# A change to a kernel

A Trainium2 kernel in Tile. Each change is traced through the code before it is run; then its result is given, and at the end why.

## The inputs

From the reference program:

~~~python
kernel_name = 'mk_adj_resnorm_d2_adj_256_068f74'
~~~

The reference program's inputs, by name, type and shape:

~~~text
x: float32 [2708, 256]
adj: float32 [2708, 2708]
L0_gnn_W1: float32 [64, 256]
L0_gnn_W2: float32 [64, 64]
L0_gnn_W3: float32 [64, 256]
L0_gnn_U1: float32 [2, 256, 256]
L0_gnn_U2: float32 [2, 256, 256]
L0_gnn_ln_g: float32 [256]
L0_gnn_ln_b: float32 [256]
L1_gnn_W: float32 [4, 256, 64]
L1_gnn_a: float32 [4, 128, 1]
~~~

## The kernel

This version passes the check below. Parts that the changes do not touch are left out, as marked.

~~~python
from contextlib import ExitStack
import concourse.bass as bass
import concourse.tile as tile
from concourse import mybir
from concourse.masks import make_identity
from concourse._compat import with_exitstack
F32 = mybir.dt.float32
BF16 = mybir.dt.bfloat16
I32 = mybir.dt.int32
AF = mybir.ActivationFunctionType
ALU = mybir.AluOpType
AX = mybir.AxisListType
PSUM = bass.MemoryType.PSUM
P = 128
TOP_P = 0.9
LN_EPS = 1e-5
NEG_SLOPE = 0.2
CHUNK = 512
CHUNKS_0, SORTED_0 = 16, 56
CHUNKS_1, SORTED_1 = 28, 48
SEGS = 7
GUESS = (-15.51493, 1.904322, -0.01908268)
STEP = (0.8376, 6.606, 0.9177, 3.68, 3.28)
JUMP = (0.665, 13.0, 0.2)
NARROW = 26.0
SPEND_FIRST, SPEND_0 = 4, (2, 2, 2, 2, 2, 1)
SPEND_BETWEEN, SPEND_1 = 6, (5, 5, 4, 5, 5, 4)
HELD = 8
LN2 = 0.6931471805599453
Z_LOW, Z_HIGH = 1e-25, 1e30
@with_exitstack
def kernel_body(
    ctx: ExitStack,
    tc: tile.TileContext,
    x: bass.AP,
    adj: bass.AP,
    adjT: bass.AP,
    w1T: bass.AP,
    w2T: bass.AP,
    w3T: bass.AP,
    u1T: bass.AP,
    u2T: bass.AP,
    ln_g: bass.AP,
    ln_b: bass.AP,
    gat_w: bass.AP,
    gat_a: bass.AP,
    out: bass.AP,
):
    nc = tc.nc
    N, D = x.shape
    DA = w1T.shape[1]
    STEPS = u1T.shape[0]
    H, _, FO = gat_w.shape
    DC = D // P
    NT = (N + P - 1) // P
    rows = [P] * 16 + [110] * 6
    assert sum(rows) == N and len(rows) == NT
    off = [sum(rows[:t]) for t in range(NT + 1)]
    chunks = [(c, min(CHUNK, N - c)) for c in range(0, N, CHUNK)]
    groups = []
    for t in range(NT):
        if groups and len(groups[-1]) < 4 and rows[groups[-1][0]] == rows[t]:
            groups[-1].append(t)
        else:
            groups.append([t])
    assert STEPS == 2 and DC == 2 and DA == 64 and H * FO == D
    const = ctx.enter_context(tc.tile_pool(name="const", bufs=1))
    small = ctx.enter_context(tc.tile_pool(name="small", bufs=4))
    def by_tile(dst, src, nt0=0, nt1=NT):
        t = nt0
        while t < nt1:
            u = t
            while u < nt1 and rows[u] == rows[t]:
                u += 1
            nc.sync.dma_start(
                dst[: rows[t], t - nt0 : u - nt0, :],
                src[off[t] : off[u]].rearrange("(t p) d -> p t d", p=rows[t]),
            )
            t = u
    xe = const.tile([P, NT, D + 1], F32, name="xe")
    nc.gpsimd.memset(xe[:, :, D : D + 1], 1.0)
    wx = const.tile([P, DC, D + 2 * H], F32, name="wx")
    ident = const.tile([P, P], F32, name="ident")
    make_identity(nc, ident)
    offdiag = const.tile([P, P], F32, name="offdiag")
    nc.vector.tensor_scalar(offdiag, ident, -1.0, 1.0, op0=ALU.mult, op1=ALU.add)
    minus_half = const.tile([P, 1], F32, name="minus_half")
    nc.gpsimd.memset(minus_half, -0.5)
    bad = const.tile([1, 1], I32, name="bad")
    def load_x():
        step = 4
        for t0 in range(0, NT, step):
            by_tile(xe[:, t0:, 0:D], x, t0, min(t0 + step, NT))
    def layernorm(dst, src, m):
        st = small.tile([P, 6], F32, name="ln_st")
        nc.vector.bn_stats(st[:m], src)
        mv = small.tile([P, 2], F32, name="ln_mv")
        nc.vector.bn_aggr(mv[:m], st[:m])
        ve = small.tile([P, 1], F32, name="ln_ve")
        nc.gpsimd.tensor_scalar(ve[:m], mv[:m, 1:2], LN_EPS, None, op0=ALU.add)
        rs = small.tile([P, 1], F32, name="ln_rs")
        nc.gpsimd.tensor_tensor(rs[:m], ve[:m], minus_half[:m], op=ALU.pow)
        nc.vector.tensor_scalar(
            dst, src, mv[:m, 0:1], rs[:m], op0=ALU.subtract, op1=ALU.mult
        )
    def weigh(acc, e, m, value, pool, ps, copies, between=None):
        def turned(n):
            grp = groups[n]
            tr = ps.tile([P, 4, P], F32, name="tr")
            for q, t in enumerate(grp):
                nc.tensor.transpose(
                    tr[: rows[t], q, :m], e[:m, off[t] : off[t + 1]], ident[:m, :m]
                )
            eT = pool.tile([P, 4, P], F32, name="eT")
            copy = copies[n % len(copies)]
            k = rows[grp[0]]
            copy(eT[:k, : len(grp), :m], tr[:k, : len(grp), :m])
            return eT
        ahead = turned(0)
        for n, grp in enumerate(groups):
            eT = ahead
            if n + 1 < len(groups):
                ahead = turned(n + 1)
            for q, t in enumerate(grp):
                nc.tensor.matmul(
                    acc, eT[: rows[t], q, :m], value(t),
                    start=(t == 0), stop=(t == NT - 1),
                )
            if between:
                between(n)
    def general_layer0():
        with ExitStack() as l0:
            rowp = l0.enter_context(tc.tile_pool(name="rowp", bufs=2))
            w0 = l0.enter_context(tc.tile_pool(name="w0", bufs=1))
            w1_sb = w0.tile([P, DC, DA], F32, name="w1_sb")
            w3_sb = w0.tile([P, DC, DA], F32, name="w3_sb")
            w2_sb = w0.tile([P, DA], F32, name="w2_sb")
            u_sb = w0.tile([P, STEPS, 2, DC, D], F32, name="u_sb")
            g_sb = w0.tile([P, D], F32, name="g_sb")
            b_sb = w0.tile([P, D], F32, name="b_sb")
            load_x()
            nc.scalar.dma_start(w1_sb, w1T.rearrange("(c p) e -> p c e", p=P))
            nc.scalar.dma_start(w3_sb, w3T.rearrange("(c p) e -> p c e", p=P))
            for s in range(STEPS):
                nc.scalar.dma_start(w2_sb[s * DA : (s + 1) * DA, :], w2T)
            for s in range(STEPS):
# ... lines 147 to 150 left out
            NB = 24
            halves = w0.tile([P, NB], F32, name="halves")
            for k in range(NB):
                nc.gpsimd.memset(halves[:, k : k + 1], 2.0 ** (-k))
            keep = l0.enter_context(tc.tile_pool(name="keep", bufs=1))
            ep = l0.enter_context(tc.tile_pool(name="ep", bufs=2))
            wk = l0.enter_context(tc.tile_pool(name="wk", bufs=1))
            tpp = l0.enter_context(tc.tile_pool(name="tpp", bufs=4))
            adjp = l0.enter_context(tc.tile_pool(name="adjp", bufs=2))
            ps_lg = l0.enter_context(tc.tile_pool(name="ps_lg", bufs=2, space=PSUM))
            ps_tr = l0.enter_context(tc.tile_pool(name="ps_tr", bufs=2, space=PSUM))
            ps_ac = l0.enter_context(tc.tile_pool(name="ps_ac", bufs=2, space=PSUM))
            ps_sm = l0.enter_context(tc.tile_pool(name="ps_sm", bufs=2, space=PSUM))
            qT = keep.tile([P, N], F32, name="qT")
            kT = keep.tile([P, N], F32, name="kT")
            xf1 = keep.tile([P, NT, D], F32, name="xf1")
            xa1 = keep.tile([P, NT, D], F32, name="xa1")
            rinv = keep.tile([P, NT], F32, name="rinv")
            def project(s, t, src):
                m = rows[t]
                lo, hi = s * DA, (s + 1) * DA
                tp = ps_sm.tile([P, DC, P], F32, name="sm")
                for c in range(DC):
                    nc.tensor.transpose(tp[:, c, :m], src[:m, c * P : (c + 1) * P], ident[:m, :m])
                xT = rowp.tile([P, DC, P], F32, name="xT")
                nc.scalar.copy(xT[:, :, :m], tp[:, :, :m])
                pj = ps_sm.tile([P, 3, P], F32, name="sm")
                for n, w in enumerate((w1_sb, w3_sb)):
                    for c in range(DC):
                        nc.tensor.matmul(
                            pj[lo:hi, n, :m], w[:, c, :], xT[:, c, :m],
                            start=(c == 0), stop=(c == DC - 1),
                        )
                h1 = rowp.tile([P, P], F32, name="h1")
                nc.scalar.copy(h1[lo:hi, :m], pj[lo:hi, 0, :m])
                nc.scalar.copy(kT[lo:hi, off[t] : off[t + 1]], pj[lo:hi, 1, :m])
                nc.tensor.matmul(
                    pj[lo:hi, 2, :m], w2_sb[lo:hi, :], h1[lo:hi, :m], start=True, stop=True
                )
                nc.scalar.copy(qT[lo:hi, off[t] : off[t + 1]], pj[lo:hi, 2, :m])
            def scores(s, t):
                m = rows[t]
                lo, hi = s * DA, (s + 1) * DA
                e = ep.tile([P, N], F32, name="e")
                for c0, w in chunks:
                    lg = ps_lg.tile([P, CHUNK], F32, name="lg")
                    nc.tensor.matmul(
                        lg[:m, :w], qT[lo:hi, off[t] : off[t + 1]], kT[lo:hi, c0 : c0 + w],
                        start=True, stop=True,
                    )
                    nc.scalar.copy(e[:m, c0 : c0 + w], lg[:m, :w])
                nmx = small.tile([P, 1], F32, name="nmx")
                nc.vector.tensor_reduce(nmx[:m], e[:m], axis=AX.X, op=ALU.max, negate=True)
                z = small.tile([P, 1], F32, name="z")
                nc.scalar.activation(e[:m], e[:m], AF.Exp, bias=nmx[:m], accum_out=z[:m])
                tau = small.tile([P, 1], F32, name="tau")
                nc.vector.tensor_scalar(tau[:m], z[:m], TOP_P, None, op0=ALU.mult)
                return e, tau
            def top_p(t, e, tau):
                m = rows[t]
                cand = small.tile([P, 1], F32, name="cand")
                mass = small.tile([P, 1], F32, name="mass")
                hit = small.tile([P, 1], F32, name="hit")
                nc.vector.memset(cand, 2.0 ** (-15 + 8))
                def evaluate():
                    scr = wk.tile([P, N], F32, name="scr")
                    nc.vector.scalar_tensor_tensor(
                        scr[:m], e[:m], cand[:m], e[:m],
                        op0=ALU.is_ge, op1=ALU.mult, accum_out=mass[:m],
                    )
                jumps = [8, 4, 2, 1]
                for k, j in enumerate(jumps):
                    evaluate()
                    nxt = jumps[k + 1] if k + 1 < len(jumps) else 0
                    up, down = 2.0 ** nxt, 2.0 ** (nxt - j)
                    nc.vector.tensor_scalar(
# ... lines 227 to 231 left out
                bits = small.tile([P, NB], F32, name="bits")
                nc.vector.tensor_scalar(bits[:m], halves[:m], cand[:m], None, op0=ALU.mult)
                nc.vector.tensor_add(cand[:m], cand[:m], bits[:m, 1:2])
                for k in range(1, NB):
# ... lines 236 to 250 left out
                same = wk.tile([P, N], BF16, name="same")
                n_same = small.tile([P, 1], F32, name="n_same")
                nc.vector.tensor_scalar(
                    same[:m], e[:m], theta[:m], None,
                    op0=ALU.is_equal, op1=ALU.add, accum_out=n_same[:m],
                )
                ntheta = small.tile([P, 1], F32, name="ntheta")
                nc.vector.tensor_scalar(ntheta[:m], theta[:m], -1.0, None, op0=ALU.mult)
                rth = small.tile([P, 1], F32, name="rth")
                nc.vector.reciprocal(rth[:m], theta[:m])
                above = small.tile([P, 1], F32, name="above")
# ... lines 262 to 264 left out
                need = small.tile([P, 1], F32, name="need")
# ... lines 266 to 268 left out
                count = wk.tile([P, N], F32, name="scr")
# ... lines 270 to 279 left out
                rden = small.tile([P, 1], F32, name="rden")
                nc.vector.reciprocal(rden[:m], mass[:m])
                return rden
            def attend(t, e, rden, cur, dst):
                m = rows[t]
                ac = ps_ac.tile([P, CHUNK], F32, name="ac")
                weigh(ac[:m, :D], e, m, lambda j: cur[: rows[j], j, 0:D],
                      tpp, ps_tr, [nc.scalar.copy])
                nc.scalar.activation(dst, ac[:m, :D], AF.Copy, scale=rden[:m])
            def walk(s, t, dst):
                m = rows[t]
                blk = adjp.tile([P, NT, P], F32, name="blk")
                by_tile(blk[:, :, :m], adjT[:, off[t] : off[t + 1]])
                cur, w = (xe, D + 1) if s == 0 else (xf1, D)
                ac = ps_ac.tile([P, CHUNK], F32, name="ac")
                for j in range(NT):
                    nc.tensor.matmul(
                        ac[:m, :w], blk[: rows[j], j, :m], cur[: rows[j], j, 0:w],
                        start=(j == 0), stop=(j == NT - 1),
                    )
                r = rinv[:m, t : t + 1]
                if s == 0:
                    rsum = small.tile([P, 1], F32, name="rsum")
                    nc.vector.tensor_scalar(rsum[:m], ac[:m, D : D + 1], 1.0, None, op0=ALU.add)
                    nc.vector.reciprocal(r, rsum[:m])
                own = rowp.tile([P, D], F32, name="own")
                nc.vector.tensor_add(own[:m], ac[:m, :D], cur[:m, t, 0:D])
                nc.vector.tensor_scalar(dst, own[:m], r, None, op0=ALU.mult)
            def finish(t, xf2, xa2):
                m = rows[t]
                terms = (xf1[:m, t, :], xa1[:m, t, :], xf2[:m], xa2[:m])
                yT = rowp.tile([P, STEPS * 2 * DC, P], F32, name="yT")
                for n in range(STEPS):
                    tp = ps_sm.tile([P, 2 * DC, P], F32, name="sm")
                    for k in range(2):
                        for c in range(DC):
                            nc.tensor.transpose(
                                tp[:, k * DC + c, :m],
                                terms[2 * n + k][:, c * P : (c + 1) * P], ident[:m, :m],
                            )
                    nc.scalar.copy(yT[:, 2 * DC * n : 2 * DC * (n + 1), :m], tp[:, :, :m])
                zp = ps_ac.tile([P, CHUNK], F32, name="ac")
                us = u_sb.rearrange("p s k c e -> p (s k c) e")
                for n in range(STEPS * 2 * DC):
                    nc.tensor.matmul(
                        zp[:m, :D], yT[:, n, :m], us[:, n, :],
                        start=(n == 0), stop=(n == STEPS * 2 * DC - 1),
                    )
                xt = xe[:m, t, 0:D]
                hh = rowp.tile([P, D], F32, name="hh")
                nc.vector.tensor_add(hh[:m], zp[:m, :D], xt)
# ... lines 331 to 335 left out
            for t in range(NT):
                project(0, t, xe[:, t, 0:D])
            for s in range(STEPS):
                cur = xe if s == 0 else xa1
                ahead = scores(s, 0)
                for t in range(NT):
# ... lines 342 to 347 left out
                    else:
                        xf = rowp.tile([P, D], F32, name="xf2")
                        xa = rowp.tile([P, D], F32, name="xa2")
# ... lines 351 to 353 left out
                    if s == 0:
                        project(1, t, xa)
                    else:
                        finish(t, xf, xa)
    def fast_layer0():
        l0 = ExitStack()
        w0 = l0.enter_context(tc.tile_pool(name="w0", bufs=1))
        rowp = l0.enter_context(tc.tile_pool(name="rowp", bufs=2))
        keep = l0.enter_context(tc.tile_pool(name="keep", bufs=1))
        HN = N // 2
        HT = NT // 2
# ... lines 365 to 368 left out
        u_sb = w0.tile([P, 2, DC, STEPS, D], F32, name="u_sb")
        wq = w0.tile([P, DC, 2, DA], F32, name="wq")
        wk_sb = w0.tile([P, DC, 2, DA], F32, name="wk_sb")
        g_sb = w0.tile([P, D], F32, name="g_sb")
        b_sb = w0.tile([P, D], F32, name="b_sb")
# ... lines 374 to 381 left out
        def constant(name, value, width=1):
            c = w0.tile([P, width], F32, name=name)
            nc.gpsimd.memset(c, value)
            return c
# ... lines 386 to 390 left out
        place = w0.tile([P, 8], F32, name="place")
# ... lines 392 to 400 left out
        wants = w0.tile([P, NT, SEGS], F32, name="wants")
        haves = w0.tile([P, NT, SEGS], F32, name="haves")
        nc.gpsimd.memset(wants, 0.0)
        nc.gpsimd.memset(haves, 0.0)
        qT = keep.tile([P, N], F32, name="qT")
        yw = keep.tile([P, NT, D], F32, name="yw")
        ba = keep.tile([P, NT, D], F32, name="ba")
        rinv = keep.tile([P, NT], F32, name="rinv")
        dram = l0.enter_context(tc.tile_pool(name="dram", bufs=1, space=bass.MemoryType.DRAM))
        c1 = [dram.tile([P, D], F32, name=f"c1_{t}") for t in range(NT)]
        c2 = [dram.tile([P, D], F32, name=f"c2_{t}") for t in range(NT)]
        sortp = l0.enter_context(tc.tile_pool(name="sortp", bufs=1))
        heldp = l0.enter_context(tc.tile_pool(name="heldp", bufs=HELD))
        finp = l0.enter_context(tc.tile_pool(name="finp", bufs=2))
        ep = l0.enter_context(tc.tile_pool(name="ep", bufs=3))
        wk = l0.enter_context(tc.tile_pool(name="wk", bufs=1))
        kT = [wk.tile([P, HN], F32, name="junk"), keep.tile([P, HN], F32, name="kT1")]
        tpp = l0.enter_context(tc.tile_pool(name="tpp", bufs=3))
        adjp = l0.enter_context(tc.tile_pool(name="adjp", bufs=3))
        ps_lg = l0.enter_context(tc.tile_pool(name="ps_lg", bufs=2, space=PSUM))
        ps_tr = l0.enter_context(tc.tile_pool(name="ps_tr", bufs=2, space=PSUM))
        ps_at = l0.enter_context(tc.tile_pool(name="ps_at", bufs=1, space=PSUM))
        ps_wk = l0.enter_context(tc.tile_pool(name="ps_wk", bufs=1, space=PSUM))
        tmp = ep.tile([P, N], F32, name="e")
# ... lines 425 to 430 left out
        tr = ps_tr.tile([P, 4, P], F32, name="tr")
        for c in range(DC):
            nc.tensor.transpose(tr[:DA, c, :], w1_raw[:, c, :], ident)
        nc.vector.tensor_copy(w1_sb, tr[:DA, 0:DC, :])
        for c in range(DC):
            tr = ps_tr.tile([P, 4, P], F32, name="tr")
            nc.tensor.matmul(
                tr[:, 0, :], w1_sb[:, c, :], w2_sb.rearrange("p h e -> p (h e)"),
                start=True, stop=True,
            )
            nc.vector.tensor_copy(wq[:, c].rearrange("p h e -> p (h e)"), tr[:, 0, :])
        def project(s, t, xT, copy_q, copy_k):
            m = rows[t]
            c0 = off[t]
            pj = ps_tr.tile([P, 4, P], F32, name="tr")
            for n, w in enumerate((wq, wk_sb)):
                for c in range(DC):
                    nc.tensor.matmul(
                        pj[:, n, :m], w[:, c].rearrange("p h e -> p (h e)"), xT[:, c, :m],
                        start=(c == 0), stop=(c == DC - 1),
                    )
            copy_q(qT[:, c0 : c0 + m], pj[:, 0, :m])
            low = max(0, min(HN - c0, m))
            if low:
                copy_k(kT[s][0:DA, c0 : c0 + low], pj[0:DA, 1, :low])
            if low < m:
                copy_k(kT[s][DA:P, c0 + low - HN : c0 + m - HN], pj[DA:P, 1, low:m])
        def turn(src, m, tp, copy):
            xT = rowp.tile([P, DC, P], F32, name="xT")
            for c in range(DC):
                nc.tensor.transpose(
                    tp[:, c, :m], src[:m, c * P : (c + 1) * P], ident[:m, :m]
                )
            copy(xT[:, :, :m], tp[:, 0:DC, :m])
            return xT
        def scores(s, t):
            m = rows[t]
            cols = slice(off[t], off[t + 1])
            e = ep.tile([P, N], F32, name="e")
            halves = e.rearrange("p (h n) -> p h n", h=2)
            zp = small.tile([P, 3], F32, name="zp")
            for n, (c0, w) in enumerate(pieces):
                lg = ps_lg.tile([P, 2, CHUNK], F32, name="lg")
                for h in range(2):
                    part = slice(h * DA, (h + 1) * DA)
                    nc.tensor.matmul(
                        lg[:m, h, :w], qT[part, cols], kT[s][part, c0 : c0 + w],
                        start=True, stop=True,
# ... lines 479 to 488 left out
            tau = new("tau", m)
            nc.gpsimd.tensor_scalar(tau, z, TOP_P, None, op0=ALU.mult)
            return e, z, tau
        def new(name, m):
            return small.tile([P, 1], F32, name=name)[:m]
        def tally(t, e, rth, func, name):
            m = rows[t]
            acc = new(name, m)
            junk = wk.tile([P, HN], F32, name="junk").bitcast(BF16)
            nc.scalar.activation(
                junk[:m], e[:m], func, scale=rth, bias=minus1[:m], accum_out=acc
            )
            return acc
        def survey(t, e, z, tau):
# ... lines 503 to 524 left out
            nc.gpsimd.tensor_scalar(g, g, 1.0 + STEP[0], STEP[3], op0=ALU.add, op1=ALU.min)
            nc.gpsimd.tensor_scalar(g, g, STEP[2], None, op0=ALU.max)
            nc.gpsimd.tensor_tensor(g, g, power[:m], op=ALU.pow)
            nc.gpsimd.tensor_mul(rth1, rth, g)
# ... lines 529 to 533 left out
        def bound(t, e, z, tau, rth, sign, over):
# ... lines 535 to 544 left out
            nc.vector.tensor_scalar(g, g, inv, 1.0 + JUMP[0], op0=ALU.mult, op1=ALU.add)
            nc.vector.tensor_scalar(g, g, JUMP[2], None, op0=ALU.max)
            nc.vector.reciprocal(hi, rth)
            nc.vector.scalar_tensor_tensor(hi, hi, g, g, op0=ALU.mult, op1=ALU.mult)
# ... lines 549 to 551 left out
            scr = wk.tile([P, N], F32, name="scr")
# ... lines 553 to 558 left out
        def candidates(s, t, src):
            m = rows[t]
            size = -(-N // parts[s])
            cand = sortp.tile([P, CHUNKS_1, 8], F32, name="cand")[:m, : parts[s]]
            for n in range(parts[s]):
                if n == parts[s] // 2:
                    yield
                nc.vector.max(cand[:, n, :], src[:m, n * size : min(N, (n + 1) * size)])
            return cand
        def settle(s, t, e, cand, tau):
# ... lines 569 to 573 left out
            work = sortp.tile([P, CHUNKS_1 * 8], F32, name="work")[:m, : parts[s] * 8]
            top = sortp.tile([P, SORTED_0], F32, name="top")[:m, :want]
            for k in range(0, want, 8):
                nc.vector.max(top[:, k : k + 8], work if k else flat)
                if k + 8 < want:
                    nc.vector.match_replace(work, top[:, k : k + 8], work if k else flat, 0.0)
            sums = sortp.tile([P, SORTED_0], F32, name="sums")[:m, :want]
            nc.vector.tensor_tensor_scan(sums, top, top, 0.0, op0=ALU.add, op1=ALU.max)
# ... lines 582 to 587 left out
            nc.vector.tensor_scalar(
                sums, top, nxt, None, op0=ALU.is_gt, op1=ALU.add, accum_out=above
            )
            key = e
            if s:
                yield
                need = new("need", m)
                upto = small.tile([P, SEGS], F32, name="upto")[:m]
# ... lines 596 to 598 left out
                )
                nc.vector.tensor_scalar(work, flat, nxt, None, op0=ALU.is_equal)
                nc.vector.tensor_reduce(
                    haves[:m, t], work.rearrange("p (s k) -> p s k", s=SEGS),
# ... lines 603 to 607 left out
                nc.vector.tensor_sub(upto, haves[:m, t], upto)
                nc.vector.tensor_scalar(wants[:m, t], upto, need, None, op0=ALU.add)
                few = sortp.tile([P, SEGS, 8], F32, name="few")[:m]
                none = sortp.tile([P, SEGS, 8], F32, name="none")[:m]
# ... lines 612 to 614 left out
                )
                nc.vector.tensor_scalar(none, few, -1.0, None, op0=ALU.add)
                nc.vector.scalar_tensor_tensor(
                    few, few, nxt, none, op0=ALU.mult, op1=ALU.add
                )
                yield
                key = wk.tile([P, N], F32, name="scr")
# ... lines 622 to 631 left out
        def search(s, t):
            e, z, tau = yield from scores(s, t)
            if s:
                seen = yield from survey(t, e, z, tau)
                src, rest = bound(t, e, z, tau, *seen)
            else:
                src, rest = e, tau
            yield
            cand = yield from candidates(s, t, src)
            yield
            ready[t] = e, (yield from settle(s, t, e, cand, rest))
        def walks():
            queue = [
                (s, t, j0, j1)
                for s in range(STEPS) for t in range(NT) for j0, j1 in ((0, HT), (HT, NT))
            ]
            def load(s, t, j0, j1):
                m = rows[t]
                blk = adjp.tile([P, NT - HT, P], F32, name="blk")
                by_tile(blk[:, :, :m], adjT[:, off[t] : off[t + 1]], j0, j1)
                return blk
            ahead = load(*queue[0])
            for n, (s, t, j0, j1) in enumerate(queue):
                m = rows[t]
                cur, w = (xe, D + 1) if s == 0 else (yw, D)
                while s and unfinished:
                    yield True
                blk = ahead
                if n + 1 < len(queue):
                    ahead = load(*queue[n + 1])
                if j0 == 0:
                    ac = ps_wk.tile([P, CHUNK], F32, name="walk")
                    if s:
                        ca, cb = (finp.tile([P, D], F32, name=k) for k in ("ca", "cb"))
                        nc.sync.dma_start(ca[:m], c1[t][:m])
                        nc.sync.dma_start(cb[:m], c2[t][:m])
                for j in range(j0, j1):
                    nc.tensor.matmul(
                        ac[:m, :w], blk[: rows[j], j - j0, :m], cur[: rows[j], j, 0:w],
                        start=(j == 0), stop=(j == NT - 1),
                    )
                    if j == NT - 1:
                        doing.append(after_walk0(t, ac) if s == 0 else finish(t, ac, ca, cb))
                        next(doing[-1])
                    yield j == NT - 1
        def after_walk0(t, ac):
            m = rows[t]
            unfinished.add(t)
            xf = rowp.tile([P, D + 1], F32, name="xf")
            nc.vector.tensor_add(xf[:m], ac[:m, : D + 1], xe[:m, t, :])
            nc.vector.reciprocal(rinv[:m, t : t + 1], xf[:m, D : D + 1])
            yield
            tp = ps_tr.tile([P, 4, P], F32, name="tr")
            xT = turn(xf, m, tp, nc.scalar.copy)
            yield
            terms1(t, xT)
            unfinished.remove(t)
        def after_attention0(t, xa):
            yield
            tp = ps_tr.tile([P, 4, P], F32, name="tr")
            xT = turn(xa, rows[t], tp, nc.scalar.copy)
            yield
            project(1, t, xT, nc.scalar.copy, nc.scalar.copy)
            yield
            terms2(t, xT)
        def terms1(t, xT):
            m = rows[t]
            cy = ps_tr.tile([P, 4, P], F32, name="tr").rearrange("p a b -> p (a b)")
            for c in range(DC):
                nc.tensor.matmul(
                    cy[:m], xT[:, c, :m], u_sb[:, 0, c].rearrange("p s e -> p (s e)"),
                    start=(c == 0), stop=(c == DC - 1),
                )
            r = rinv[:m, t : t + 1]
            cs = rowp.tile([P, D], F32, name="cs")
            nc.scalar.activation(cs[:m], cy[:m, 0:D], AF.Copy, scale=r)
            nc.scalar.activation(yw[:m, t, :], cy[:m, D : 2 * D], AF.Copy, scale=r)
            own = rowp.tile([P, D], F32, name="own")
            nc.gpsimd.tensor_scalar(own[:m], yw[:m, t, :], r, None, op0=ALU.mult)
            nc.gpsimd.tensor_add(cs[:m], cs[:m], own[:m])
            nc.gpsimd.tensor_add(cs[:m], cs[:m], xe[:m, t, 0:D])
            nc.gpsimd.dma_start(c1[t][:m], cs[:m])
        def terms2(t, xT):
            m = rows[t]
            cy = ps_tr.tile([P, 4, P], F32, name="tr").rearrange("p a b -> p (a b)")
            for c in range(DC):
                nc.tensor.matmul(
                    cy[:m], xT[:, c, :m], u_sb[:, 1, c].rearrange("p s e -> p (s e)"),
                    start=(c == 0), stop=(c == DC - 1),
                )
            cs = rowp.tile([P, D], F32, name="cs")
            nc.scalar.copy(cs[:m], cy[:m, 0:D])
            nc.scalar.copy(ba[:m, t, :], cy[:m, D : 2 * D])
            nc.gpsimd.dma_start(c2[t][:m], cs[:m])
        def finish(t, ac, ca, cb):
            m = rows[t]
            xt = xe[:m, t, 0:D]
            xw = rowp.tile([P, D], F32, name="xw")[:m]
            nc.scalar.activation(xw, ac[:m, :D], AF.Copy, scale=rinv[:m, t : t + 1])
            yield
            while t not in held:
                yield
            hh = heldp.tile([P, D], F32, name="hh", bufs=4)[:m]
            nc.gpsimd.tensor_add(ca[:m], ca[:m], cb[:m])
            nc.gpsimd.tensor_add(ca[:m], ca[:m], held.pop(t)[:m])
            nc.gpsimd.tensor_add(hh, ca[:m], xw)
            yield
            for last in range(2):
                st, mv = small.tile([P, 6], F32, name="ln_st")[:m], small.tile([P, 2], F32, name="ln_mv")[:m]
                nc.vector.bn_stats(st, hh)
                nc.vector.bn_aggr(mv, st)
                yield
                yield
                ve, rs = new("ln_ve", m), new("ln_rs", m)
                nc.gpsimd.tensor_scalar(ve, mv[:, 1:2], LN_EPS, None, op0=ALU.add)
                nc.gpsimd.tensor_tensor(rs, ve, minus_half[:m], op=ALU.pow)
                yield
                yield
                nc.vector.tensor_scalar(
                    xt if last else hh, hh, mv[:, 0:1], rs, op0=ALU.subtract, op1=ALU.mult
                )
                yield
                yield
                if not last:
                    nc.gpsimd.tensor_mul(hh, hh, g_sb[:m])
                    nc.gpsimd.tensor_add(hh, hh, b_sb[:m])
                    nc.gpsimd.tensor_add(hh, hh, xt)
                    yield
                    yield
        going, doing, unfinished = [], [], set()
        ready, held = {}, {}
        stream = walks()
        owed = [0]
        def advance(parts):
            for g in list(parts):
                if next(g, parts) is parts:
                    parts.remove(g)
        def slot(spend, begin=None):
            advance(going)
            if begin and begin[1] < NT:
                going.append(search(*begin))
                next(going[-1])
            advance(doing)
            owed[0] += spend
            while owed[0] > 0:
                owed[0] -= 1
                if next(stream, True):
                    break
        def step(s, cur, spend):
            for t in range(NT):
                m = rows[t]
                e, rden = ready.pop(t)
                ac = ps_at.tile([P, CHUNK], F32, name="att")
                def between(n):
                    last = n == len(groups) - 1
                    if last:
                        pool = heldp if s else rowp
                        xa = pool.tile([P, D], F32, name=f"xa{s}")
                        nc.scalar.activation(xa[:m], ac[:m, :D], AF.Copy, scale=rden)
                        if s:
                            held[t] = xa
                        else:
                            doing.append(after_attention0(t, xa))
                    slot(spend[n], (s, t + 3) if last else None)
                weigh(ac[:m, :D], e, m, lambda j: cur[: rows[j], j, 0:D],
                      tpp, ps_tr, [nc.scalar.copy], between)
        def layer1_weights():
            tmp = ep.tile([P, N], F32, name="e")
            wg = tmp[:, 0 : DC * D].rearrange("p (c h o) -> p c h o", c=DC, h=H)
            ga = tmp[:, DC * D : DC * D + 2 * D].rearrange("p (h o) -> p h o", h=H)
            pr = tmp[:, DC * D + 2 * D : DC * D + 3 * D].rearrange("p (h o) -> p h o", h=H)
            for c in range(DC):
                nc.scalar.dma_start(
                    wg[:, c], gat_w[:, c * P : (c + 1) * P, :].rearrange("h p o -> p h o")
                )
            nc.scalar.dma_start(
                ga.rearrange("p h o -> p (h o)"),
                gat_a.rearrange("h o u -> (h o u)").partition_broadcast(P),
            )
            for c in range(DC):
                nc.gpsimd.tensor_copy(wx[:, c, 0:D], wg[:, c].rearrange("p h o -> p (h o)"))
                for k in range(2):
                    lo = FO * (1 - k)
                    nc.vector.tensor_mul(pr, wg[:, c], ga[:, :, lo : lo + FO])
                    nc.vector.tensor_reduce(
                        wx[:, c, D + k * H : D + (k + 1) * H], pr, axis=AX.X, op=ALU.add
                    )
        for t in range(NT):
            tp = ps_lg.tile([P, 2, CHUNK], F32, name="lg")
            xT = turn(xe[:, t, 0:D], rows[t], tp[:, 0, :].rearrange("p (c m) -> p c m", m=P),
                      nc.scalar.copy if t % 2 else nc.vector.tensor_copy)
            project(0, t, xT, nc.scalar.copy, nc.vector.tensor_copy)
        slot(0, (0, 0))
        slot(0, (0, 1))
        for n in range(6):
            slot(SPEND_FIRST, (0, 2) if n == 5 else None)
        layer1_weights()
        step(0, xe, SPEND_0)
        while doing:
            slot(SPEND_BETWEEN)
        for t in range(3):
            for n in range(6):
                slot(SPEND_BETWEEN, None if n else (1, t))
                if t == 2:
                    break
        step(1, ba, SPEND_1)
        owed[0] = 0
        while doing:
            slot(NT)
        good = small.tile([P, 2, NT], F32, name="good")
        for s, r in enumerate(sorted_):
            z, nxt, most, above, left = facts[s]
            ok, more = good[:, s, :], small.tile([P, NT], F32, name="more")
            nc.vector.tensor_tensor(ok, most, nxt, op=ALU.is_le)
            nc.vector.scalar_tensor_tensor(
                ok, nxt, 0.0, ok, op0=ALU.is_gt, op1=ALU.mult
            )
            if s:
                nc.vector.tensor_tensor(wants, wants, haves, op=ALU.min)
                nc.vector.tensor_reduce(more, wants, axis=AX.X, op=ALU.max)
                nc.vector.scalar_tensor_tensor(
                    ok, more, 8.0, ok, op0=ALU.is_le, op1=ALU.mult
                )
                nc.vector.tensor_tensor(more, most, nxt, op=ALU.is_equal)
                nc.vector.tensor_add(above, above, left)
                nc.vector.tensor_scalar(above, above, float(r), None, op0=ALU.is_lt)
                nc.vector.tensor_mul(more, more, above)
                nc.vector.scalar_tensor_tensor(
                    ok, more, 0.0, ok, op0=ALU.is_equal, op1=ALU.mult
                )
                nc.vector.scalar_tensor_tensor(
                    ok, left, float(r), ok, op0=ALU.is_lt, op1=ALU.mult
                )
            else:
                nc.vector.tensor_add(more, above, left)
                nc.vector.scalar_tensor_tensor(
                    ok, more, float(r), ok, op0=ALU.is_equal, op1=ALU.mult
                )
            nc.vector.scalar_tensor_tensor(
                ok, z, Z_LOW, ok, op0=ALU.is_gt, op1=ALU.mult
            )
            nc.vector.scalar_tensor_tensor(
                ok, z, Z_HIGH, ok, op0=ALU.is_lt, op1=ALU.mult
            )
        total = small.tile([P, 1], F32, name="total")
        nc.vector.tensor_reduce(
            total, good.rearrange("p s t -> p (s t)"), axis=AX.X, op=ALU.add
        )
        pt = ps_wk.tile([P, CHUNK], F32, name="walk")
        nc.tensor.matmul(pt[0:1, 0:1], total, ones, start=True, stop=True)
        nc.vector.tensor_scalar(
            bad, pt[0:1, 0:1], -1.0, float(2 * NT * P), op0=ALU.mult, op1=ALU.add
        )
        l0.close()
    fast_layer0()
    flag = nc.values_load(bad[0:1, 0:1])
    with tc.If(flag > 0):
        general_layer0()
    with ExitStack() as l1:
        keep = l1.enter_context(tc.tile_pool(name="keep1", bufs=1))
        pp = l1.enter_context(tc.tile_pool(name="pp", bufs=2))
        GT = 8
        spans = [list(range(g, min(g + GT, NT))) for g in range(0, NT, GT)]
        GW = GT * rows[0]
        v = keep.tile([P, NT, H, FO], F32, name="v")
        bj = keep.tile([P, NT, H, 32], F32, name="bj")
        tj = keep.tile([P, NT, H], F32, name="tj")
        s_src = keep.tile([P, NT, H], F32, name="s_src")
        with ExitStack() as pre:
            ps_x = pre.enter_context(tc.tile_pool(name="ps_x", bufs=2, space=PSUM))
            ps_w = pre.enter_context(tc.tile_pool(name="ps_w", bufs=2, space=PSUM))
            for t in range(NT):
                m = rows[t]
                tp = ps_x.tile([P, DC, P], F32, name="tp")
                for c in range(DC):
                    nc.tensor.transpose(
                        tp[:, c, :m], xe[:m, t, c * P : (c + 1) * P], ident[:m, :m]
                    )
                xT = pp.tile([P, DC, P], F32, name="xT")
                nc.scalar.copy(xT[:, :, :m], tp[:, :, :m])
                wp = ps_w.tile([P, D + 2 * H], F32, name="wp")
                for c in range(DC):
                    nc.tensor.matmul(
                        wp[:m], xT[:, c, :m], wx[:, c, :],
                        start=(c == 0), stop=(c == DC - 1),
                    )
                b = small.tile([P, H], F32, name="b_j")
                nc.scalar.activation(b[:m], wp[:m, D : D + H], AF.Exp)
                nc.scalar.activation(
                    tj[:m, t, :], wp[:m, D : D + H], AF.Exp, scale=NEG_SLOPE - 1.0
                )
                nc.vector.tensor_copy(s_src[:m, t, :], wp[:m, D + H : D + 2 * H])
                nc.vector.tensor_tensor(
                    v[:m, t], wp[:m, 0:D].rearrange("p (h o) -> p h o", h=H),
                    b[:m].unsqueeze(2).to_broadcast([m, H, FO]), op=ALU.mult,
                )
                nc.gpsimd.tensor_copy(bj[:m, t], b[:m].unsqueeze(2).to_broadcast([m, H, 32]))
        rp = l1.enter_context(tc.tile_pool(name="rp", bufs=2))
        adjp = l1.enter_context(tc.tile_pool(name="adjp1", bufs=4))
        pj = l1.enter_context(tc.tile_pool(name="pj", bufs=2))
        ps_v = l1.enter_context(tc.tile_pool(name="ps_v", bufs=1, space=PSUM))
        ps_u = l1.enter_context(tc.tile_pool(name="ps_u", bufs=2, space=PSUM))
        def targets(g):
            r = rp.tile([P, H, GW], F32, name="r")
            i0 = off[spans[g][0]]
            for t in spans[g]:
                m = rows[t]
                tr = ps_u.tile([P, H, P], F32, name="aux")
                for h in range(H):
                    nc.tensor.transpose(
                        tr[:, h, :m], s_src[:m, t, h : h + 1].to_broadcast([m, P]),
                        ident[:m, :m],
                    )
                nc.scalar.activation(
                    r[:, :, off[t] - i0 : off[t + 1] - i0], tr[:, :, :m], AF.Exp, scale=1.0 - NEG_SLOPE
                )
            return r
        def neighbours(g, j):
            k = rows[j]
            i0, i1 = off[spans[g][0]], off[spans[g][-1] + 1]
            bar = adjp.tile([P, GW], F32, name="bar")[:k, : i1 - i0]
            nc.sync.dma_start(bar, adjT[off[j] : off[j + 1], i0:i1])
            nc.scalar.activation(bar, bar, AF.Sign)
            if j in spans[g]:
                own = bar[:, off[j] - i0 : off[j + 1] - i0]
                nc.gpsimd.tensor_mul(own, own, offdiag[:k, :k])
                nc.gpsimd.tensor_add(own, own, ident[:k, :k])
            nc.scalar.activation(bar, bar, AF.Square)
            return bar
        def settle(g, val, den):
            for t in spans[g]:
                m = rows[t]
                cols = slice(off[t] - off[spans[g][0]], off[t + 1] - off[spans[g][0]])
                u = ps_u.tile([P, H, P], F32, name="aux")
                for q in range(2):
                    nc.tensor.transpose(u[:m, q, :], val[:, q, cols], ident)
                nc.tensor.transpose(u[:m, 2, :], den[:, cols], ident)
                rden = small.tile([P, H], F32, name="rden")
                nc.vector.reciprocal(
                    rden[:m], u[:m, 2, :].rearrange("p (h o) -> p h o", h=H)[:, :, 0]
                )
                res = pp.tile([P, H, FO], F32, name="res")
# ... lines 974 to 977 left out
                flat = res[:m].rearrange("p h o -> p (h o)")
                nc.gpsimd.tensor_add(flat, flat, xe[:m, t, 0:D])
                o = pp.tile([P, D], F32, name="o")
                layernorm(o[:m], flat, m)
                nc.sync.dma_start(out[off[t] : off[t + 1], :], o[:m])
        r = targets(0)
        due = None
        for g, span in enumerate(spans):
            gw = off[span[-1] + 1] - off[span[0]]
            cuts = [(c, min(CHUNK, gw - c)) for c in range(0, gw, CHUNK)]
            acc = [
                [ps_v.tile([P, CHUNK], F32, name=f"acc{k}_{c}") for c in range(len(cuts))]
                for k in range(3)
            ]
            for j in range(NT):
# ... lines 993 to 1000 left out
                for h in range(H):
                    pt = pj.tile([P, GW], F32, name=f"pt{h}")
# ... lines 1003 to 1007 left out
                    if h % 2 == 1:
                        for c, (c0, w) in enumerate(cuts):
                            for q in range(2):
                                nc.tensor.matmul(
                                    acc[h // 2][c][q * FO : (q + 1) * FO, :w],
                                    v[:k, j, h - 1 + q, :],
                                    pts[h - 1 + q][:k, c0 : c0 + w], **at,
                                )
                for c, (c0, w) in enumerate(cuts):
                    for h in range(H):
                        nc.tensor.matmul(
                            acc[2][c][h * 32 : (h + 1) * 32, :w],
                            bj[:k, j, h, :], pts[h][:k, c0 : c0 + w], **at,
                        )
            r = r_next
            val = pp.tile([P, 2, GW], F32, name="val")
            den = pp.tile([P, GW], F32, name="den")
# ... lines 1025 to 1030 left out
_ARGS = [
    ("x", "x", None),
    ("adj", "adj", None),
    ("adjT", "adj", (1, 0)),
    ("w1T", "L0_gnn_W1", (1, 0)),
# ... lines 1036 to 1038 left out
    ("u2T", "L0_gnn_U2", (0, 2, 1)),
    ("ln_g", "L0_gnn_ln_g", None),
    ("ln_b", "L0_gnn_ln_b", None),
    ("gat_w", "L1_gnn_W", None),
    ("gat_a", "L1_gnn_a", None),
]
_OUT = ((2708, 256), "float32")
def kernel(**inputs):
# ... lines 1047 to 1053 left out
    for name, source, order in _ARGS:
        a = _np.asarray(inputs[source])
        a = _np.ascontiguousarray(a if order is None else a.transpose(order))
        arrays[f"in_{name}_dram"] = a
        args.append(
            nc.dram_tensor(
# ... lines 1060 to 1064 left out
    args.append(nc.dram_tensor("out_0_dram", shape, dt, kind="ExternalOutput").ap())
    with _tile.TileContext(nc) as tc:
        kernel_body(tc, *args)
    r = _run(nc, [arrays], core_ids=[0])
    return r.results[0]["out_0_dram"]
~~~

## The check

Each version is built for the chip and then run in the instruction-level simulator with its race detector on. The run must end, and the outputs must be finite and agree with the reference within bounds. A version can fail by a data race, a semaphore race, a deadlock, NaN or inf, wrong values, a read of memory that it has not written, or a refusal by the build. The simulator fills memory that was never written with NaN and refuses most reads of bytes that still belong to an earlier tile. Tile gives a tile its slot at its first write; tiles of one tag take their slots in the order in which the code first writes them, while other ready work may be reordered; a deadlock over slots is found when the kernel is built.

## Change 1, to the kernel above

~~~diff
--- before.py
+++ after.py
@@ -758,6 +758,7 @@
                     nc.gpsimd.tensor_add(hh, hh, xt)
                     yield
                     yield
+        engines = {nc.tensor.engine, nc.scalar.engine, nc.vector.engine, nc.gpsimd.engine}
         going, doing, unfinished = [], [], set()
         ready, held = {}, {}
         stream = walks()
@@ -821,23 +822,24 @@
             xT = turn(xe[:, t, 0:D], rows[t], tp[:, 0, :].rearrange("p (c m) -> p c m", m=P),
                       nc.scalar.copy if t % 2 else nc.vector.tensor_copy)
             project(0, t, xT, nc.scalar.copy, nc.vector.tensor_copy)
-        slot(0, (0, 0))
-        slot(0, (0, 1))
-        for n in range(6):
-            slot(SPEND_FIRST, (0, 2) if n == 5 else None)
         layer1_weights()
-        step(0, xe, SPEND_0)
-        while doing:
-            slot(SPEND_BETWEEN)
-        for t in range(3):
+        with tc.manual_schedule(engines=engines):
+            slot(0, (0, 0))
+            slot(0, (0, 1))
             for n in range(6):
-                slot(SPEND_BETWEEN, None if n else (1, t))
-                if t == 2:
-                    break
-        step(1, ba, SPEND_1)
-        owed[0] = 0
-        while doing:
-            slot(NT)
+                slot(SPEND_FIRST, (0, 2) if n == 5 else None)
+            step(0, xe, SPEND_0)
+            while doing:
+                slot(SPEND_BETWEEN)
+            for t in range(3):
+                for n in range(6):
+                    slot(SPEND_BETWEEN, None if n else (1, t))
+                    if t == 2:
+                        break
+            step(1, ba, SPEND_1)
+            owed[0] = 0
+            while doing:
+                slot(NT)
         good = small.tile([P, 2, NT], F32, name="good")
         for s, r in enumerate(sorted_):
             z, nxt, most, above, left = facts[s]
~~~

### Trace

1. Hunks in order.
 - Hunk 1 adds `engines = {nc.tensor.engine, nc.scalar.engine, nc.vector.engine, nc.gpsimd.engine}`. It touches no buffer, and `nc.sync` is not in the set.
 - Hunk 2a moves `layer1_weights()` ahead of the first `slot`. It touches tag `e` of `ep` (bufs=3) and `wx`, with scalar-queue DMAs plus gpsimd and vector work.
 - Hunk 2b puts all `slot`/`step` calls inside `with tc.manual_schedule(engines=engines):`. The calls and their arguments are unchanged. What changes is how the four engines' instructions are ordered. Pools touched are those used by `search`, `walks`, `finish`, `weigh` and the `after_*` generators.

2. The move of `layer1_weights`: who owns the `e` slots?
 - Before the change, the order of `e` tiles was setup `tmp`, e(0,0), e(0,1), e(0,2), weights `tmp`. The fifth tile needed the slot of e(0,0), which `step(0)` reads later in the code. Only reordering made that work.
 - After the change, the order is setup `tmp` (slot 0), weights `tmp` (slot 1), e(0,0) (slot 2), e(0,1) (slot 0), e(0,2) (slot 1). Every earlier reader of slots 0 and 1 stands before the block.
 - e(0,3) starts in the last `between` of tile 0, after the transposes of e(0,0) have been emitted. The order closes.

3. Are the moved bytes valid? `wg` and `ga` come from the kernel inputs `gat_w` and `gat_a`. `wx` is read only in layer 1, as `wx[:, c, :]`. `pr` is rewritten per k in order on vector, and Tile tracks these accesses. This closes.

4. What does the block demand? A manual schedule over four engines takes the scheduler's freedom away: each named engine issues in the order the code emits. The rule to test is then whether the first write to a tile whose tag has no free slot is emitted before the last access of the tile that must leave. If it is, and the releasing instruction sits behind it on the same engine, nothing can move. The Trainium skill's VectorE queue is strict FIFO (the TensorE page gives ScalarE, VectorE and GpSimdE as strict FIFO), so a blocked head holds everything behind it.

5. PSUM tags under that rule.
 - `walk` (bufs=1): at `j == NT - 1`, `next(doing[-1])` emits the `xf` add or the `xw` activation at once, before the next tile's first matmul.
 - `att` (bufs=1): it is read by the `xa` activation at the last group, before the next `t`.
 - `tr` (bufs=2): each tile is filled and copied out without a yield between, in `turned`, `turn`, `project`, `terms1` and `terms2`.
 - These close by emission order.

6. `rowp` (bufs=2).
 - `xT` from `after_attention0` lives from the turn to `terms2`, two slots later. One from `after_walk0` lives one slot.
 - Attentions come every 6 slots. Walks come every 11 slots at 2 per slot, or about every 3.7 slots at 6 per slot. A third `xT` inside one lifetime does not arise. This closes.

7. `xw` and `held`: can the walk run ahead in `step(1)`?
 - Spent before it: 24, then 22*11 = 242, a few slots of 6, and 13*6 = 78. That is about 370 of 484, so about 110 matmuls remain.
 - `step(1)` spends 28 per tile. Walk-1 tile k ends near (110 + 22(k+1))/28: 4.7 for k=0, 18.1 for k=17, 21.2 for k=21. `held[k]` arrives near k+1.
 - The walk leads by under one tile, and `held` holds about five against `HELD = 8`. No blockage shows there.

8. The search generators and `sortp` (bufs=1): how far apart do searches start?
 - `slot(0, (0, 0))` appends search A=(0,0) and calls `next` on it once.
 - `slot(0, (0, 1))` first advances A, then appends B=(0,1) and calls `next` once. B is therefore one yield behind A. Later starts are six slots apart: (0,2) at n=5, (0,3) at the end of tile 0.
 - Both run s=0 through `yield from scores(s, t)`, then `src, rest = e, tau`, `yield`, `candidates`, `yield`, `settle`. `scores` is partly left out; its printed loop runs over `pieces`, shared by both tiles.

9. Trips through `candidates` for s=0, where `parts[s]` is 16 by `CHUNKS_0` and the inner yield falls at n == 8. Let slot k be the one in which A enters.
 - Slot k: A emits `nc.vector.max(cand[:, n, :], ...)` for n = 0..7. This first write takes the only `cand` slot. A then yields.
 - Slot k+1: `advance(going)` takes A first, which emits n = 8..15, returns, and stops at the `yield` after `candidates`. Then B enters and emits its own `cand` maxima for n = 0..7, a first write to tag `cand`.
 - Slot k+2: A enters `settle` and emits `nc.vector.max(top[:, k : k + 8], work if k else flat)` and `match_replace(..., work if k else flat, 0.0)`, where `flat` stands for A's `cand`.

10. Does A free `cand` before B's write at slot k+1? The allocation is `sortp.tile([P, CHUNKS_1, 8], F32, name="cand")`, from `tc.tile_pool(name="sortp", bufs=1)`: one slot. A's readers are vector instructions emitted at slot k+2, after B's eight maxima at slot k+1. B's first maximum waits for the release of A's tile. That release depends on A's `settle` reads, which stand behind B's maximum on the same vector queue. The wait cannot be met.

11. Why did this run before? Without the block, A's reads are ready work and may pass B's waiting maximum; same-tag first writes are held in order. A's reads are not first writes of `cand`, so they went ahead and released the slot. The new block covers vector and removes that pass.

12. Could an omitted line break the one-slot offset? Lines 479 to 488 of `scores` and 569 to 573 of `settle` are left out. The latter are emitted no earlier than slot k+2, so they cannot bring A's reads forward. The former would need a yield count depending on t within s=0, and nothing printed suggests one.

13. Remaining places, briefly. `work`, `top` and `sums` share the single-slot `sortp` and the same one-slot offset, so two yields inside `settle` between the first write and the last access of one of them would repeat the pattern. `scr` serves searches six slots apart in s=1, with deciding lines left out. `ca`, `cb` and `blk` load on sync, outside the set.

14. Weighing. The reads and writes of the moved weights are sound, and most tags follow emission order. The `cand` cycle is met in the first two searches on every schedule that keeps vector in emission order. The forecast is a slot deadlock, found when the kernel is built. What remains uncertain is how strictly the block holds order.

Verdict before the run: it deadlocks (chance of passing: 12 in 100).

### Result

The version deadlocked.

~~~text
DeadlockException: Deadlock detected!
Tile cand_588 (needed by I-589, InstMax from kernel.py::566) is waiting for a slot of tag 'cand' (without tag= or offset=, a tile's tag is its name) of pool 'sortp' (bufs=1); all of that tag's slots are held by cand_553.
Tile blk_1009 (needed by I-1010, InstDMACopy from kernel.py::75) is waiting for a slot of tag 'blk' (without tag= or offset=, a tile's tag is its name) of pool 'adjp' (bufs=3); all of that tag's slots are held by blk_633, blk_720, blk_830.
If the tiles on a line above must be live at the same time, raise bufs= for their tag or give some of them another tag.
  line 1068, in kernel: with _tile.TileContext(nc) as tc:
~~~

## Trying a fix

Steps 8 to 10 found it: `cand_588` is tile (0,1)'s, needed by the `InstMax`, and `cand_553` is tile (0,0)'s, in `sortp` with bufs=1. `blk_1009` is likely a follower. The repair must space these two starts six slots apart, like all later ones, which spares SBUF.

~~~diff
--- before.py
+++ after.py
@@ -825,5 +825,6 @@
         layer1_weights()
         with tc.manual_schedule(engines=engines):
-            slot(0, (0, 0))
+            for n in range(6):
+                slot(0, None if n else (0, 0))
             slot(0, (0, 1))
             for n in range(6):
~~~

The passing kernel pops `ready[0]` after eight advances of search (0,0), so a first-layer search ends by its eighth. A search six slots later reaches `cand` at its second advance at the earliest, after the older search has ended in that slot. No space or walk spending changes. The risk is a second cycle in the second layer, over `scr` or a `small` tag, whose deciding lines are left out. The trace's other counts favour a pass. Chance of passing: 77 in 100.

The patched version passed the check.

The run confirms that starting search (0,1) six slots after (0,0) removes the deadlock and that no second cycle over `scr` or a `small` tag stops the build. The fix did not have to be this spacing, as the word "must" above says: the message also offers more slots or another tag, which was not tried. The run does not show the smallest safe gap; the patched version was not run on a chip. The patch cures the fault. The printed code shows no other starts one slot apart.

## Why change 1 failed

The deciding rule is that, on an engine kept in code order, a tile's first write must not stand ahead of an access that has to finish before the slot it needs is released. Here the slot is the only one of `cand`, and the access is a read by its holder on the same engine. It comes from the code and the message. The same two `slot` calls stand in the first passing kernel, where no manual block held vector and the reads could go ahead of the waiting maximum.

On a chip. The build stops while the instructions are being ordered, so no program exists and nothing reaches a chip.

The trace in hindsight. Steps 9 and 10 decided it: the message names exactly that tag, pool and instruction, and the patched version passes once the starts are spread.

Step 6 is false in "Walks come every 11 slots at 2 per slot": `SPEND_0` sums to 11 over six slots, so 22 matmuls take 12 slots. Its conclusion is unaffected.

Steps 4 and 11 rested on a guess about what the manual block enforces; the result bears it out for vector. Step 12 left open lines 479 to 488 of `scores`; the result bears out that they do not break the offset. Step 13 put `blk` aside as loaded outside the set, yet the message lists it as waiting too, likely because its release depends on tensor matmuls. The second-layer searches, left open there, hold in the patched version.

To carry over. When a change pins engines to code order, check for each tag whose slots can all be taken that the accesses which free a slot do not stand behind the first write that needs it, on that write's pinned engine or through a wait on another engine. With generators, count yields from the actual start slots. A tag with one slot is only the tightest case.
